# A change to a kernel

A Trainium2 kernel in Tile. Each change is traced through the code before it is run; then its result is given, and at the end why.

## The reference

~~~python
import numpy as np
import jax
import jax.numpy as jnp
def _softmax(x, axis=-1):
    return jax.nn.softmax(x, axis=axis)
def _gelu(x):
    return jax.nn.gelu(x, approximate=True)
def _silu(x):
    return jax.nn.silu(x)
def _sigmoid(x):
    return jax.nn.sigmoid(x)
def _layernorm(x, axis=-1, eps=1e-5):
    m = jnp.mean(x, axis=axis, keepdims=True)
    v = jnp.var(x, axis=axis, keepdims=True)
    return (x - m) / jnp.sqrt(v + eps)
def _scatter_add(tgt, idx, src, axis=0):
    return tgt.at[idx].add(src)
def _segment_sum(src, seg, n):
    return jax.ops.segment_sum(src, seg, n)
kernel_name = 'mk_adj_resnorm_d2_adj_256_4917a7'
def setup_inputs(seed: int = 0):
    np.random.seed(seed)
    _w = jnp.asarray
    def _rec_inputs():
        import jax
        import jax.numpy as jnp
        _gk = jax.random.key(seed)
        x = -0.0002928 + 1 * jax.random.normal(jax.random.fold_in(_gk, 1), (8, 2048, 256), jnp.float32)
        _a = jax.random.bernoulli(jax.random.fold_in(_gk, 2), 0.00390625, (2048, 2048))
        _a = jnp.logical_or(_a, jnp.swapaxes(_a, -1, -2))
        _a = jnp.logical_or(_a, jnp.eye(2048, dtype=bool))
        adj = _a.astype(jnp.int32)
        return x, adj
    x, adj = _rec_inputs()
    def _L0_gnn_setup():
        import jax, jax.numpy as jnp
        import numpy as np
        ALPHA = 0.2
        NEG_INF = -1000000000000.0
        key = jax.random.key(seed)
        k1, k2, k3, k4, k5 = jax.random.split(key, 5)
        B, N, C_in, C_out = (8, 2048, 256, 256)
        inp = jax.random.normal(k1, (B, N, C_in), dtype=jnp.float32)
        adj = jax.random.randint(k2, (N, N), 0, 2, dtype=jnp.int32)
        limit = 1.414 * np.sqrt(6.0 / (C_in + C_out))
        W1 = jax.random.uniform(k3, (C_in, C_out), jnp.float32, -limit, limit)
        W2 = jax.random.uniform(k4, (C_in, C_out), jnp.float32, -limit, limit)
        W3 = jax.random.uniform(k5, (C_in, C_out), jnp.float32, -limit, limit)
        return {'inp': inp, 'adj': adj, 'W1': W1, 'W2': W2, 'W3': W3}
    _L0_gnn_all = _L0_gnn_setup()
    _L0_gnn_in = {k: v for k, v in _L0_gnn_all.items() if k in ('W1', 'W2', 'W3', )}
    del _L0_gnn_all
    def _L1_gnn_setup():
        import jax, jax.numpy as jnp
        import numpy as np
        IN_DIM = 256
        OUT_DIM = 64
        NUM_HEADS = 4
        ALPHA = 0.2
        NEG_INF = -9000000000000000.0
        key = jax.random.key(seed)
        k1, k2, k3, k4 = jax.random.split(key, 4)
        B, N = (4, 2048)
        h = jax.random.normal(k1, (B, N, IN_DIM), dtype=jnp.float32)
        adj = jax.random.randint(k2, (N, N), 0, 2, dtype=jnp.int32)
        W = jax.random.normal(k3, (IN_DIM, NUM_HEADS * OUT_DIM), dtype=jnp.float32) * (1.0 / np.sqrt(IN_DIM))
        a = jax.random.normal(k4, (2 * OUT_DIM,), dtype=jnp.float32) * (1.0 / np.sqrt(2 * OUT_DIM))
        return {'h': h, 'adj': adj, 'W': W, 'a': a}
    _L1_gnn_all = _L1_gnn_setup()
    _L1_gnn_in = {k: v for k, v in _L1_gnn_all.items() if k in ('W', 'a', )}
    del _L1_gnn_all
    return {
        "x": x,
        "adj": adj,
        "L0_gnn_W1": _L0_gnn_in["W1"],
        "L0_gnn_W2": _L0_gnn_in["W2"],
        "L0_gnn_W3": _L0_gnn_in["W3"],
        "L1_gnn_W": _L1_gnn_in["W"],
        "L1_gnn_a": _L1_gnn_in["a"],
    }
def reference(x, adj, L0_gnn_W1, L0_gnn_W2, L0_gnn_W3, L1_gnn_W, L1_gnn_a):
    import jax
    import jax.numpy as jnp
    def _L0_gnn_ref(inp, adj, W1, W2, W3):
        import jax, jax.numpy as jnp
        import numpy as np
        ALPHA = 0.2
        NEG_INF = -1000000000000.0
        h1 = jnp.einsum('bnc,cd->bnd', inp, W1)
        h2 = jnp.einsum('bnc,cd->bnd', inp, W2)
        h3 = jnp.einsum('bnc,cd->bnd', inp, W3)
        e = jnp.einsum('bnd,bmd->bnm', h1, h2)
        e = jax.nn.leaky_relu(e, ALPHA)
        e = jnp.where(adj[None, :, :] > 0, e, NEG_INF)
        attention = jax.nn.softmax(e, axis=-1)
        h_prime = jnp.einsum('bnm,bmd->bnd', attention, h3)
        return jax.nn.relu(h_prime)
    def _L1_gnn_ref(h, adj, W, a):
        import jax, jax.numpy as jnp
        import numpy as np
        IN_DIM = 256
        OUT_DIM = 64
        NUM_HEADS = 4
        ALPHA = 0.2
        NEG_INF = -9000000000000000.0
        B, N, _ = h.shape
        H, D = (NUM_HEADS, OUT_DIM)
        q = (h @ W).reshape(B, N, H, D)
        a_src, a_dst = (a[:D], a[D:])
        e_src = jnp.einsum('bnhd,d->bnh', q, a_src)
        e_dst = jnp.einsum('bnhd,d->bnh', q, a_dst)
        e = e_src[:, :, None, :] + e_dst[:, None, :, :]
        e = jnp.where(e >= 0, e, ALPHA * e)
        mask = (adj > 0)[None, :, :, None]
        e = jnp.where(mask, e, NEG_INF)
        attn = jax.nn.softmax(e, axis=2)
        h_prime = jnp.einsum('bijh,bjhd->bihd', attn, q)
        return jax.nn.elu(h_prime.reshape(B, N, H * D))
    x = _layernorm(x + _L0_gnn_ref(x, adj, L0_gnn_W1, L0_gnn_W2, L0_gnn_W3), axis=-1)
    x = _layernorm(x + _L1_gnn_ref(x, adj, L1_gnn_W, L1_gnn_a), axis=-1)
    return x
_drawn_inputs = setup_inputs
def setup_inputs(seed=0):
    import zlib
    import numpy as np
    out = dict(_drawn_inputs(seed))
    spreads = {}
    factors = {}
    for name, (base, spread) in spreads.items():
        noise = np.random.default_rng([zlib.crc32(name.encode()), seed]).standard_normal(out[name].shape)
        drawn = base * np.exp(spread * noise) if base else spread * noise
        out[name] = jnp.asarray(drawn.astype(out[name].dtype))
    for name, factor in factors.items():
        out[name] = (out[name] * factor).astype(out[name].dtype)
    return out
~~~

## The kernel

This version passes the check below.

~~~python
from collections import deque
from contextlib import ExitStack
import concourse.bass as bass
import concourse.tile as tile
from concourse import mybir
from concourse.bass import ts
from concourse.masks import make_identity
from concourse._compat import with_exitstack
F32 = mybir.dt.float32
BF16 = mybir.dt.bfloat16
I32 = mybir.dt.int32
I16 = mybir.dt.int16
I8 = mybir.dt.int8
AF = mybir.ActivationFunctionType
ALU = mybir.AluOpType
AX = mybir.AxisListType
PSUM = bass.MemoryType.PSUM
AT = bass.IndirectOffsetOnAxis
P = 128
ALPHA = 0.2
EPS = 1e-5
H = 4
D = 64
MASKED = -127.0
DOWN = 2.0**-60
UP = 2.0**60
LOWEST = -3.0e38
SLOTS = (38, 24, 23, 21, 20, 19, 19, 18, 17, 17, 16, 15, 15, 14, 13, 12)
CHUNK = 2
RING = 16
LEAD = 5
class Weights:
    def __init__(self, nc, const, tmp, ps_tile, w1, w2, w3, wq, a, C, tag):
        KC = C // P
        self.ident = const.tile([P, P], F32, tag="ident", name=f"{tag}ident")
        make_identity(nc, self.ident)
        self.mhalf = const.tile([P, 1], F32, tag="mhalf", name=f"{tag}mhalf")
        nc.gpsimd.memset(self.mhalf, -0.5)
        self.w3 = const.tile([P, KC, C], F32, tag="w3", name=f"{tag}w3_sb")
        self.wqs = const.tile([P, KC, C + 2 * H], F32, tag="wqs", name=f"{tag}wqs")
        self.A = const.tile([P, KC, C], F32, tag="A", name=f"{tag}A")
        a_bc = const.tile([P, 2 * D], F32, tag="a_bc", name=f"{tag}a_bc")
        w12 = tmp.tile([P, 2, KC, C], F32, tag="t", name=f"{tag}w12")
        wT = tmp.tile([P, 2, KC, C], F32, tag="t", name=f"{tag}wT")
        for t, src in ((w12[:, 0], w1), (w12[:, 1], w2), (self.w3, w3)):
            nc.scalar.dma_start(t, src.rearrange("(k p) d -> p k d", p=P))
        nc.scalar.dma_start(self.wqs[:, :, :C], wq.rearrange("(k p) d -> p k d", p=P))
        nc.scalar.dma_start(a_bc, a.rearrange("(o d) -> o d", o=1).to_broadcast([P, 2 * D]))
        for i in range(2):
            pt = ps_tile(f"{tag}ps_w{i}")
            ptv = pt[:, : KC * C].rearrange("p (k d) -> p k d", k=KC)
            for kd in range(KC):
                for kc in range(KC):
                    nc.tensor.transpose(
                        ptv[:, kd, ts(kc, P)], w12[:, i, kc, ts(kd, P)], self.ident
                    )
            nc.vector.tensor_copy(wT[:, i], ptv)
        pa = ps_tile(f"{tag}ps_A")
        for kc in range(KC):
            for kd in range(KC):
                nc.tensor.matmul(
                    pa[:, ts(kc, C)],
                    lhsT=wT[:, 0, kd, ts(kc, P)],
                    rhs=wT[:, 1, kd, :],
                    start=(kd == 0),
                    stop=(kd == KC - 1),
                )
        nc.vector.tensor_copy(self.A, pa[:, : KC * C].rearrange("p (k d) -> p k d", k=KC))
        for k in range(KC):
            for j in range(2):
                prod = tmp.tile([P, H, D], F32, tag="t", name=f"{tag}wa_{k}_{j}")
                nc.vector.tensor_tensor(
                    prod,
                    self.wqs[:, k, :C].rearrange("p (h d) -> p h d", h=H),
                    a_bc[:, ts(j, D)].unsqueeze(1).to_broadcast([P, H, D]),
                    ALU.mult,
                )
                nc.vector.tensor_reduce(
                    self.wqs[:, k, C + j * H : C + (j + 1) * H], prod, AX.X, ALU.add
                )
    def rows_of(self, nc, const, j, C):
        self.wd = const.tile([P, C // P, P], F32, tag="wd", name="wd")
        nc.gpsimd.memset(self.wd, 0.0)
        for k in range(C // P):
            nc.vector.tensor_copy(
                self.wd[:, k, :].rearrange("p (h r) -> p h r", h=H)[:, :, 0],
                self.wqs[:, k, C + j * H : C + (j + 1) * H],
            )
@with_exitstack
def fast_path(
    ctx: ExitStack,
    tc: tile.TileContext,
    x: bass.AP,
    adj: bass.AP,
    w1: bass.AP,
    w2: bass.AP,
    w3: bass.AP,
    wq: bass.AP,
    a: bass.AP,
    out: bass.AP,
    flag: bass.AP,
):
    nc = tc.nc
    B, N, C = x.shape
    NT = N // P
    KC = C // P
    HB = B // 2
    HC = HB * C
    HG = HB * H
    HW = HC // 2
    QW = HW + HG // 2
    offs = [sum(SLOTS[:t]) for t in range(NT)]
    total = sum(SLOTS)
    const = ctx.enter_context(tc.tile_pool(name="const", bufs=1))
    ring = ctx.enter_context(tc.tile_pool(name="ring", bufs=RING))
    xop = ctx.enter_context(tc.tile_pool(name="xown", bufs=2))
    xrp = ctx.enter_context(tc.tile_pool(name="xres", bufs=4))
    gp = ctx.enter_context(tc.tile_pool(name="g", bufs=2))
    wp = ctx.enter_context(tc.tile_pool(name="wide", bufs=4))
    hsp = ctx.enter_context(tc.tile_pool(name="hs", bufs=2))
    ep = ctx.enter_context(tc.tile_pool(name="e", bufs=3))
    sp = ctx.enter_context(tc.tile_pool(name="small", bufs=4))
    ps = ctx.enter_context(tc.tile_pool(name="ps", bufs=4, space=PSUM))
    psa = ctx.enter_context(tc.tile_pool(name="psa", bufs=4, space=PSUM))
    def ps_tile(name):
        return ps.tile([P, 512], F32, tag="ps", name=name)
    def acc_tile(name):
        return psa.tile([P, 512], F32, tag="acc", name=name)
    def ring_tile(name):
        return ring.tile([P, CHUNK * 2 * QW], F32, tag="ring", name=name)
    def wide_tile(name):
        return wp.tile([P, 2 * QW], F32, tag="t", name=name)
    def gather(dst, table, index):
        nc.gpsimd.indirect_dma_start(
            out=dst, out_offset=None, in_=table, in_offset=AT(ap=index, axis=0)
        )
    def scatter(group, table, index, src):
        nc.gpsimd.engine_nop()
        ins = nc.gpsimd.indirect_dma_start(
            out=table, out_offset=AT(ap=index, axis=0), in_=src, in_offset=None
        )
        tc.declare_no_dep(ins.ins, group=group, reason="no row is written twice")
        tc.add_to_no_dep_group(group, ins.ins)
    xg = [tc.dram_tile([N, HC], F32, name=f"xg_{h}") for h in range(2)]
    edges = tc.dram_tile([N, N], F32, name="edges")
    x1s = [tc.dram_tile([N, HC], F32, name=f"x1s_{h}") for h in range(2)]
    qg = [tc.dram_tile([N, 2 * QW], F32, name=f"qg_{h}") for h in range(2)]
    own_d = [tc.dram_tile([N, HG], F32, name=f"own_{h}") for h in range(2)]
    meta_d = tc.dram_tile([N, 64], I32, name="meta_d")
    w = Weights(nc, const, wp, ps_tile, w1, w2, w3, wq, a, C, "")
    ident = w.ident
    adjs = []
    for it in range(NT):
        r = ring_tile(f"adj_{it}")[:, :N]
        nc.sync.dma_start(r.bitcast(I32), adj[ts(it, P), :])
        adjs.append(r)
    count = wp.tile([P, N], I16, tag="t", name="count")
    nc.gpsimd.iota(count, pattern=[[1, N]], base=1, channel_multiplier=0)
    ids = const.tile([P, NT], F32, tag="ids", name="ids")
    nc.gpsimd.iota(
        ids, pattern=[[P, NT]], base=0, channel_multiplier=1, allow_small_or_imprecise_dtypes=True
    )
    meta = hsp.tile([P, NT, 64], I32, tag="hs", name="meta")
    nc.gpsimd.memset(meta, 0)
    cap = const.tile([P, NT], F32, tag="cap", name="cap")
    for t in range(NT):
        nc.gpsimd.memset(cap[:, t : t + 1], float(SLOTS[t]))
    ones = const.tile([P, P], F32, tag="ones", name="ones")
    nc.gpsimd.memset(ones, 1.0)
    deg = const.tile([P, NT], F32, tag="deg", name="deg")
    junk = hsp.tile([P, N], BF16, tag="hs", name="junk")
    for it in range(NT):
        v = adjs[it]
        nc.vector.scalar_tensor_tensor(v, v.bitcast(I32), 0.0, count, ALU.is_gt, ALU.mult)
        nc.scalar.activation(junk, v, AF.Sign, accum_out=deg[:, it : it + 1])
        nc.sync.dma_start(edges[ts(it, P), :], v)
    for b in range(HB):
        nc.sync.dma_start(xg[0][:, ts(b, C)], x[b])
    key = const.tile([P, NT], F32, tag="key", name="key")
    nc.vector.scalar_tensor_tensor(key, deg, float(N), ids, ALU.mult, ALU.subtract)
    nkey = const.tile([P, NT], F32, tag="nkey", name="nkey")
    nc.vector.tensor_scalar_mul(nkey, key, -1.0)
    spread = ring_tile("spread")[:, :N]
    keys = ring_tile("keys")[:, :N]
    for c in range(NT // 4):
        nc.vector.tensor_tensor(
            spread[:, ts(c, 512)].rearrange("p (t n) -> p t n", t=4),
            ident.unsqueeze(1).to_broadcast([P, 4, P]),
            key[:, ts(c, 4)].unsqueeze(2).to_broadcast([P, 4, P]),
            ALU.mult,
        )
        pk = ps_tile(f"ps_key_{c}")
        nc.tensor.matmul(pk, lhsT=ones, rhs=spread[:, ts(c, 512)], start=True, stop=True)
        nc.scalar.copy(keys[:, ts(c, 512)], pk)
    rank = const.tile([P, NT], F32, tag="rank", name="rank")
    ranki = const.tile([P, NT], I32, tag="ranki", name="ranki")
    sign = const.tile([P, NT // 2], F32, tag="sign", name="sign")
    nc.vector.tensor_copy(meta[:, :, 0], ids)
    nc.vector.tensor_copy(meta[:, :, 1], deg)
    junk1 = ring_tile("junk1")[:, :N]
    for it in range(NT):
        if it % 2 == 0:
            nc.vector.tensor_scalar(
                junk1, keys, key[:, it : it + 1], 0.0, ALU.is_gt, ALU.add,
                accum_out=rank[:, it : it + 1],
            )
            continue
        i = it // 2
        nc.scalar.activation(
            junk, keys, AF.Sign, bias=nkey[:, it : it + 1], accum_out=sign[:, i : i + 1]
        )
        nc.vector.tensor_scalar(
            rank[:, it : it + 1], sign[:, i : i + 1], 0.5, 0.5 * (N - 1), ALU.mult, ALU.add
        )
        nc.vector.tensor_copy(ranki[:, it - 1 : it + 1], rank[:, it - 1 : it + 1])
        for j in (it - 1, it):
            scatter("meta", meta_d[:, :], ranki[:, j : j + 1], meta[:, j, :])
    metas = wp.tile([P, NT, 64], I32, tag="t", name="metas")
    nc.sync.dma_start(metas, meta_d.rearrange("(t p) n -> p t n", p=P))
    order = const.tile([P, NT], I32, tag="order", name="order")
    nc.vector.tensor_copy(order, metas[:, :, 0])
    degs = const.tile([P, NT], F32, tag="degs", name="degs")
    nc.vector.tensor_copy(degs, metas[:, :, 1])
    orderR = const.tile([P, NT, 2], I32, tag="orderR", name="orderR")
    orderP = const.tile([P, NT, 2], I32, tag="orderP", name="orderP")
    oidx = const.tile([P, 2, 2, NT, 2], I32, tag="oidx", name="oidx")
    cofs = const.tile([P, 1], F32, tag="cofs", name="cofs")
    idx = const.tile([P, total], I32, tag="idx", name="idx")
    idx2 = const.tile([P, 2, SLOTS[0]], I32, tag="idx2", name="idx2")
    neg = const.tile([P, total], F32, tag="neg", name="neg")
    high = const.tile([P, 1], F32, tag="high", name="high")
    nc.vector.tensor_scalar(high, ids[:, 0:1], 63.5, None, ALU.is_gt)
    nc.vector.tensor_scalar_mul(cofs, high, 2.0 * N)
    meta_r = meta_d.rearrange("(t r p) n -> p t r n", r=2, p=64)
    for c in range(2):
        nc.sync.dma_start(orderR[64 * c : 64 * c + 64], meta_r[:, :, :, 0])
    nc.vector.tensor_scalar(orderP, orderR, 2.0, high, ALU.mult, ALU.add)
    def checks():
        worst = wide_tile("worst")[:, :P]
        nc.gpsimd.memset(worst, 0.0)
        bad = const.tile([P, 2 * NT], F32, tag="bad", name="bad")
        nc.vector.tensor_tensor(bad[:, :NT], degs, cap, ALU.is_gt)
        nc.vector.tensor_scalar(bad[:, NT:], degs, 0.5, None, ALU.is_lt)
        nc.vector.tensor_reduce(worst[:, 0:1], bad, AX.X, ALU.max)
        yield
        pb = ps_tile("ps_bad")
        nc.tensor.transpose(pb[:, :P], worst, ident)
        yield
        most = const.tile([P, 1], F32, tag="most", name="most")
        nc.vector.tensor_reduce(most[0:1, :], pb[0:1, :P], AX.X, ALU.max)
        nc.vector.tensor_copy(flag, most[0:1, :])
        yield
        for h in range(2):
            for j in range(2):
                nc.vector.tensor_scalar(
                    oidx[:, h, j], orderR, cofs, float((h * HB + j) * N), ALU.add, ALU.add
                )
    def layernorm(y, dst, name):
        st = sp.tile([P, HB, nc.vector.BN_STATS_DIM], F32, tag="st", name=f"st_{name}", bufs=2)
        mv = sp.tile([P, HB, nc.vector.BN_AGGR_DIM], F32, tag="mv", name=f"mv_{name}")
        for b in range(HB):
            nc.vector.bn_stats(st[:, b, :], y[:, b, :])
            nc.vector.bn_aggr(mv[:, b, :], st[:, b, :])
            if b % 2 == 1:
                yield
        rstd = sp.tile([P, HB], F32, tag="rstd", name=f"rstd_{name}")
        nc.gpsimd.tensor_scalar_add(rstd, mv[:, :, 1], EPS)
        nc.gpsimd.tensor_tensor(rstd, rstd, w.mhalf.to_broadcast([P, HB]), ALU.pow)
        yield
        nmr = sp.tile([P, HB], F32, tag="nmr", name=f"nmr_{name}")
        nc.vector.scalar_tensor_tensor(nmr, mv[:, :, 0], -1.0, rstd, ALU.mult, ALU.mult)
        yield
        for b in range(HB):
            nc.scalar.activation(
                dst[:, b, :], y[:, b, :], AF.Identity,
                bias=nmr[:, b : b + 1], scale=rstd[:, b : b + 1],
            )
            if b % 2 == 1:
                yield
    def transposed(src, name, dst):
        for i in range(2):
            pt = ps_tile(f"ps_t_{name}_{i}")
            for j in range(4):
                nc.tensor.transpose(pt[:, ts(j, P)], src[:, ts(4 * i + j, P)], ident)
            yield
            nc.scalar.copy(dst[:, ts(i, 512)], pt)
        yield
    def projected(srcT, weight, name, evict):
        for i in range(2):
            pp = ps_tile(f"ps_p_{name}_{i}")
            for j in range(2):
                for k in range(KC):
                    nc.tensor.matmul(
                        pp[:, ts(j, C)],
                        lhsT=srcT[:, ts((2 * i + j) * KC + k, P)],
                        rhs=weight[:, k, :],
                        start=(k == 0),
                        stop=(k == KC - 1),
                    )
            yield
            evict(i, pp)
        yield
    class Unit:
        def __init__(self, layer, h, t):
            self.layer, self.h, self.t = layer, h, t
            self.K = SLOTS[t]
            self.name = f"{layer}_{h}_{t}"
            wide = self.K <= RING * CHUNK * 3 // 4
            self.parts = [(0, HB, None)] if wide else [(2 * q, 2, q) for q in range(2)]
            self.chunks = [[] for _ in self.parts]
            self.p = [None] * len(self.parts)
            self.ready = False
    scored, tabled = [0], [0]
    evictions = deque()
    clock = [0]
    credits = [RING]
    jobs = deque()
    def chunk_job(u, i, c):
        b0, nb, q = u.parts[i]
        size = CHUNK * HB // nb
        n = min(size, u.K - c * size)
        r = ring_tile(f"s_{u.name}_{i}_{c}")
        table = (xg, qg)[u.layer][u.h]
        w_ = table.shape[1] * nb // HB
        rows = r[:, : size * w_].rearrange("p (s w) -> p s w", s=size)
        table = table[:, :] if q is None else table.rearrange("n (q c) -> (n q) c", q=2)
        for s in range(n):
            k = c * size + s
            o = offs[u.t] + k
            gather(rows[:, s, :], table, idx[:, o : o + 1] if q is None else idx2[:, q, k : k + 1])
        u.chunks[i].append((rows, n, clock[0]))
    def pump():
        while jobs and credits[0] > 0 and jobs[0][0]():
            credits[0] -= 1
            jobs.popleft()[1]()
    listed = [False] * NT
    loaded = {}
    def list_job(t):
        r = ring_tile(f"nb_{t}")[:, :N]
        gather(r, edges[:, :], order[:, t : t + 1])
        loaded[t] = r
    def neighbours(t):
        K, o = SLOTS[t], offs[t]
        while t not in loaded:
            yield
        v = loaded[t]
        rounds = -(-K // 8)
        m = sp.tile([P, 40], F32, tag="m", name=f"m_{t}")
        for i in range(rounds):
            nc.vector.max(m[:, ts(i, 8)], v)
            yield
            if i + 1 < rounds:
                nc.vector.match_replace(v, m[:, ts(i, 8)], v, 0.0)
                yield
        credits[0] += 1
        nc.vector.tensor_scalar(idx[:, o : o + K], m[:, :K], 1.0, 0.0, ALU.subtract, ALU.max)
        nc.vector.tensor_scalar(neg[:, o : o + K], m[:, :K], 0.5, LOWEST, ALU.is_lt, ALU.mult)
        if t == 0:
            for q in range(2):
                nc.vector.tensor_scalar(
                    idx2[:, q, :], idx[:, :K], 2.0, float(q), ALU.mult, ALU.add
                )
        listed[t] = True
    def before0(u):
        xo = xop.tile([P, HC], F32, tag="xo", name=f"xo_{u.name}")
        gather(xo, xg[u.h][:, :], order[:, u.t : u.t + 1])
        u.xr = xrp.tile([P, 2, HW], F32, tag="xr", name=f"xr_{u.name}")
        for r in range(2):
            gather(
                u.xr[:, r, :],
                xg[u.h].rearrange("n (q c) -> (n q) c", q=2),
                orderP[:, u.t, r : r + 1],
            )
        for _ in range(4):
            yield
        xT = wide_tile(f"xT_{u.name}")
        yield from transposed(xo, f"x_{u.name}", xT)
        while scored[0] < u.index - 1:
            yield
        u.g = gp.tile([P, HC], F32, tag="g", name=f"g_{u.name}")
        yield from projected(
            xT, w.A, f"g_{u.name}", lambda i, pp: nc.scalar.copy(u.g[:, ts(i, 512)], pp)
        )
        u.ready = True
    def logits0(u):
        while not u.ready:
            yield 0
        for i, (b0, nb, q) in enumerate(u.parts):
            n, K, o = f"{u.name}_{i}", u.K, offs[u.t]
            size = CHUNK * HB // nb
            e = ep.tile([P, nb, K], F32, tag="e", name=f"e_{n}")
            for k in range(K):
                c, s = divmod(k, size)
                while len(u.chunks[i]) <= c:
                    yield 0
                while clock[0] < u.chunks[i][c][2] + 3:
                    yield 0
                rows = u.chunks[i][c][0]
                for b in range(nb):
                    jt = sp.tile([P, C], BF16, tag="j", name=f"j_{n}_{k}_{b}", bufs=1)
                    nc.vector.tensor_tensor_reduce(
                        out=jt,
                        in0=rows[:, s, ts(b, C)],
                        in1=u.g[:, ts(b0 + b, C)],
                        scale=1.0,
                        scalar=0.0,
                        op0=ALU.mult,
                        op1=ALU.add,
                        accum_out=e[:, b, k : k + 1],
                    )
                yield nb / HB
            p = e
            wide = [P, nb, K]
            nc.vector.scalar_tensor_tensor(p, e, ALPHA, e, ALU.mult, ALU.max)
            nc.vector.tensor_tensor(
                p, p, neg[:, o : o + K].unsqueeze(1).to_broadcast(wide), ALU.add
            )
            m = sp.tile([P, nb], F32, tag="m0", name=f"m0_{n}")
            nc.vector.tensor_reduce(m, p, AX.X, ALU.max)
            nc.vector.tensor_tensor(p, p, m.unsqueeze(2).to_broadcast(wide), ALU.subtract)
            nc.scalar.activation(p, p, AF.Exp)
            yield 0
            sm = sp.tile([P, nb], F32, tag="s0", name=f"s0_{n}")
            nc.vector.tensor_reduce(sm, p, AX.X, ALU.add)
            nc.vector.reciprocal(sm, sm)
            nc.vector.tensor_tensor(p, p, sm.unsqueeze(2).to_broadcast(wide), ALU.mult)
            u.p[i] = p
            yield 0
    def add_slot(u, acc, i, k, rows, s):
        b0, nb, q = u.parts[i]
        w_ = (HW, QW)[u.layer]
        for c in range(2) if q is None else (q,):
            for r in range(2):
                rr = slice(64 * r, 64 * r + 64)
                nc.tensor.matmul(
                    acc[r][64 * c : 64 * c + 64, :],
                    lhsT=ident[rr, rr],
                    rhs=rows[rr, s, (c - b0 // 2) * w_ : (c - b0 // 2) * w_ + HW],
                    start=(k == 0),
                    stop=(k == u.K - 1),
                    tile_position=(64 * r, 64 * c),
                )
    def sums0(u):
        acc = None
        for i, (b0, nb, q) in enumerate(u.parts):
            while u.p[i] is None:
                yield 0
            size = CHUNK * HB // nb
            if acc is None:
                acc = [acc_tile(f"acc_{u.name}_{r}") for r in range(2)]
            for k in range(u.K):
                c, s = divmod(k, size)
                rows, n, _ = u.chunks[i][c]
                for b in range(nb):
                    v = rows[:, s, ts(b, C)]
                    nc.scalar.activation(v, v, AF.Copy, scale=u.p[i][:, b, k : k + 1])
                while evictions:
                    evictions.popleft()()
                add_slot(u, acc, i, k, rows, s)
                if s == n - 1:
                    credits[0] += 1
                yield nb / HB
        def evict():
            u.hs = hsp.tile([P, HC], F32, tag="hs", name=f"hs_{u.name}")
            for r in range(2):
                nc.scalar.copy(u.hs[:, ts(r, HW)], acc[r])
        evictions.append(evict)
    def after0(u):
        h, t, n = u.h, u.t, u.name
        while evictions:
            evictions.popleft()()
        hs = u.hs
        hT = wide_tile(f"hT_{n}")
        yield from transposed(hs, f"h_{n}", hT)
        y = wide_tile(f"y0_{n}")[:, :HC]
        def residual(i, pp):
            nc.vector.scalar_tensor_tensor(
                y[:, ts(i, 512)], pp, 0.0, u.xr[:, i, :], ALU.max, ALU.add
            )
        yield from projected(hT, w.w3, f"h_{n}", residual)
        yb = y.rearrange("p (b c) -> p b c", b=HB)
        yield from layernorm(yb, yb, n)
        nc.sync.dma_start(x1s[h][ts(t, P), :], y)
        x1T = wide_tile(f"x1T_{n}")
        yield from transposed(y, f"x1_{n}", x1T)
        qrow = wide_tile(f"q_{n}").rearrange("p (r w) -> p r w", r=2)
        so = sp.tile([P, 2, HG // 2], F32, tag="so", name=f"so_{n}", bufs=2)
        for i in range(HB):
            r, j = divmod(i, 2)
            pq = ps_tile(f"ps_q_{n}_{i}")
            for k in range(KC):
                nc.tensor.matmul(
                    pq[:, : C + 2 * H],
                    lhsT=x1T[:, ts(i * KC + k, P)],
                    rhs=w.wqs[:, k, :],
                    start=(k == 0),
                    stop=(k == KC - 1),
                )
            yield
            nc.scalar.copy(qrow[:, r, ts(j, C)], pq[:, :C])
            nc.vector.tensor_copy(so[:, r, ts(j, H)], pq[:, C : C + H])
            nc.vector.tensor_copy(
                qrow[:, r, HW + j * H : HW + (j + 1) * H], pq[:, C + H : C + 2 * H]
            )
            if j == 1:
                yield
                scatter(
                    f"q{h}",
                    qg[h].rearrange("n (q c) -> (n q) c", q=2),
                    orderP[:, t, r : r + 1],
                    qrow[:, r, :],
                )
        for c in range(2):
            nc.sync.dma_start(
                own_d[h][ts(t, P), ts(c, HG // 2)].rearrange("(r p) g -> p r g", r=2),
                so[64 * c : 64 * c + 64],
            )
    def before1(u):
        h, t = u.h, u.t
        u.xr = xrp.tile([P, 2, HW], F32, tag="xr", name=f"xr_{u.name}")
        nc.sync.dma_start(u.xr.rearrange("p r c -> p (r c)"), x1s[h][ts(t, P), :])
        u.own = sp.tile([P, HG], F32, tag="own", name=f"own_{u.name}")
        nc.sync.dma_start(u.own, own_d[h][ts(t, P), :])
        u.ready = True
        yield
    def logits1(u):
        while not u.ready:
            yield 0
        K, o = u.K, offs[u.t]
        for i, (b0, nb, q) in enumerate(u.parts):
            n = f"{u.name}_{i}"
            size = CHUNK * HB // nb
            nh = nb // 2
            groups = nb * H
            wide = [P, K, groups]
            so = u.own[:, b0 * H : b0 * H + groups].rearrange("p (c g) -> p c g", c=nh)
            e = ep.tile(wide, F32, tag="e", name=f"e_{n}")
            for c in range(-(-K // size)):
                while len(u.chunks[i]) <= c:
                    yield 0
                while clock[0] < u.chunks[i][c][2] + 5:
                    yield 0
                rows, ns, _ = u.chunks[i][c]
                nc.vector.tensor_tensor(
                    e[:, c * size : c * size + ns, :].rearrange("p s (c g) -> p s c g", c=nh),
                    rows[:, :ns, :].rearrange("p s (c w) -> p s c w", c=nh)[:, :, :, HW:],
                    so.unsqueeze(1).to_broadcast([P, ns, nh, HG // 2]),
                    ALU.add,
                )
                yield ns * nb / HB
            p = e
            nc.vector.scalar_tensor_tensor(p, e, ALPHA, e, ALU.mult, ALU.max)
            nc.vector.tensor_tensor(
                p, p, neg[:, o : o + K].unsqueeze(2).to_broadcast(wide), ALU.add
            )
            yield 0
            m = sp.tile([P, HG], F32, tag="m1", name=f"m1_{n}")[:, :groups]
            nc.vector.tensor_reduce(m, p.rearrange("p k c -> p c k"), AX.X, ALU.max)
            nc.vector.tensor_tensor(p, p, m.unsqueeze(1).to_broadcast(wide), ALU.subtract)
            nc.scalar.activation(p, p, AF.Exp)
            yield 0
            yield 0
            sm = sp.tile([P, HG], F32, tag="s1", name=f"s1_{n}")[:, :groups]
            nc.vector.tensor_reduce(sm, p.rearrange("p k c -> p c k"), AX.X, ALU.add)
            nc.vector.reciprocal(sm, sm)
            pw = ps_tile(f"p_{n}")[:, : K * groups].rearrange("p (k c) -> p k c", k=K)
            nc.vector.tensor_tensor(pw, p, sm.unsqueeze(1).to_broadcast(wide), ALU.mult)
            u.p[i] = pw
            yield 0
    def sums1(u):
        acc = None
        while evictions:
            evictions.popleft()()
        for i, (b0, nb, q) in enumerate(u.parts):
            while u.p[i] is None:
                yield 0
            size = CHUNK * HB // nb
            nh = nb // 2
            if acc is None:
                acc = [acc_tile(f"acc_{u.name}_{r}") for r in range(2)]
            for c in range(-(-u.K // size)):
                rows, n, _ = u.chunks[i][c]
                k0 = c * size
                v = rows[:, :n, :].rearrange("p s (c w) -> p (s c) w", c=nh)
                v = v[:, :, :HW].rearrange("p a (g d) -> p a g d", d=D)
                pv = u.p[i][:, k0 : k0 + n, :].rearrange("p k (c g) -> p (k c) g", c=nh)
                nc.vector.tensor_tensor(
                    v, v, pv.unsqueeze(3).to_broadcast([P, n * nh, HG // 2, D]), ALU.mult
                )
                for s in range(n):
                    add_slot(u, acc, i, k0 + s, rows, s)
                    if s == n - 1:
                        credits[0] += 1
                    yield nb / HB
        u.acc = acc
    def after1(u):
        h, t, n = u.h, u.t, u.name
        ex = wide_tile(f"ex_{n}")[:, :HC]
        for r in range(2):
            nc.scalar.activation(ex[:, ts(r, HW)], u.acc[r], AF.Exp)
        nc.scalar.activation(ex, ex, AF.Relu, bias=ones[:, 0:1], scale=-1.0)
        yield
        yield
        y = u.xr.rearrange("p r c -> p (r c)")
        nc.vector.tensor_tensor(y, y, ex, ALU.subtract)
        yield
        for r in range(2):
            nc.vector.scalar_tensor_tensor(
                u.xr[:, r, :], u.acc[r], 0.0, u.xr[:, r, :], ALU.max, ALU.add
            )
        yield
        o = wide_tile(f"o_{n}")[:, :HC].rearrange("p (b c) -> p b c", b=HB)
        yield from layernorm(y.rearrange("p (b c) -> p b c", b=HB), o, n)
        for r in range(2):
            for j in range(2):
                scatter(
                    "out",
                    out.rearrange("b n c -> (b n) c"),
                    oidx[:, h, j, t, r : r + 1],
                    o[:, 2 * r + j, :],
                )
            yield
    up = list(range(NT))[::-1]
    units = [Unit(0, h, t) for h in range(2) for t in up]
    units += [Unit(1, 0, t) for t in up] + [Unit(1, 1, t) for t in up[::-1]]
    for j, u in enumerate(units):
        if j == 0:
            for t in up[:3]:
                jobs.append((lambda: True, lambda t=t: list_job(t)))
        elif j + 2 < NT:
            t = up[j + 2]
            jobs.append((lambda: True, lambda t=t: list_job(t)))
        for i, (b0, nb, q) in enumerate(u.parts):
            size = CHUNK * HB // nb
            for c in range(-(-u.K // size)):
                jobs.append(
                    (
                        lambda u=u: listed[u.t] and (u.layer == 0 or tabled[0] >= NT * (u.h + 1)),
                        lambda u=u, i=i, c=c: chunk_job(u, i, c),
                    )
                )
    for j, u in enumerate(units):
        u.index = j
    before = (before0, before1)
    logits = (logits0, logits1)
    sums = (sums0, sums1)
    after = (after0, after1)
    ahead = [0.0]
    def all_logits():
        for u in units:
            yield from logits[u.layer](u)
            scored[0] += 1
    def finish(u):
        yield from after[u.layer](u)
        if u.layer == 0:
            tabled[0] += 1
    stream = all_logits()
    queues = [deque() for _ in range(3)]
    starts, ends, lists = queues
    def tick(limit):
        pump()
        for _ in range(2):
            if ahead[0] < limit:
                ahead[0] += next(stream, 0)
        for queue in queues:
            for _ in range(min(len(queue), 2)):
                if queue and next(queue[0], queue) is queue:
                    queue.popleft()
        clock[0] += 1
    for t in up[:3]:
        lists.append(neighbours(t))
    for u in units[:2]:
        starts.append(before[u.layer](u))
    ends.append(checks())
    for j, u in enumerate(units):
        if j + 2 < len(units):
            v = units[j + 2]
            starts.append(before[v.layer](v))
        if 0 < j and j + 2 < NT:
            lists.append(neighbours(up[j + 2]))
        while len(ends) > 1:
            tick(0)
        if 2 <= j < 10:
            b, half = divmod(j - 2, 2)
            n = ts(half, N // 2)
            nc.sync.dma_start(xg[1][n, ts(b, C)], x[HB + b, n])
        left = float(u.K)
        for share in sums[u.layer](u):
            ahead[0] -= share
            left -= share
            tick(left + units[min(j + 1, len(units) - 1)].K + LEAD)
        ends.append(finish(u))
    while any(queues):
        tick(0)
@with_exitstack
def general_path(
    ctx: ExitStack,
    tc: tile.TileContext,
    x: bass.AP,
    adj: bass.AP,
    w1: bass.AP,
    w2: bass.AP,
    w3: bass.AP,
    wq: bass.AP,
    a: bass.AP,
    out: bass.AP,
):
    nc = tc.nc
    B, N, C = x.shape
    NT = N // P
    KC = C // P
    NCH = N // 512
    const = ctx.enter_context(tc.tile_pool(name="gconst", bufs=1))
    maskp = ctx.enter_context(tc.tile_pool(name="gmask", bufs=1))
    xp = ctx.enter_context(tc.tile_pool(name="gxrow", bufs=NT))
    widep = ctx.enter_context(tc.tile_pool(name="gwide", bufs=2 * H))
    valp = ctx.enter_context(tc.tile_pool(name="gval", bufs=1))
    tp = ctx.enter_context(tc.tile_pool(name="gt", bufs=4))
    ptp = ctx.enter_context(tc.tile_pool(name="gpT", bufs=2))
    ep = ctx.enter_context(tc.tile_pool(name="gepi", bufs=2))
    sp = ctx.enter_context(tc.tile_pool(name="gsmall", bufs=8))
    ps = ctx.enter_context(tc.tile_pool(name="gps", bufs=3, space=PSUM))
    psa = ctx.enter_context(tc.tile_pool(name="gpsa", bufs=2, space=PSUM))
    def ps_tile(name):
        return ps.tile([P, 1024], F32, tag="ps", name=name)
    def wide_tile(name):
        return widep.tile([P, N], F32, tag="wide", name=name)
    w = Weights(nc, const, tp, ps_tile, w1, w2, w3, wq, a, C, "g")
    w.rows_of(nc, const, 1, C)
    ident = w.ident
    mask = maskp.tile([P, NT, N], I8, tag="mask", name="gmask")
    for it in range(NT):
        t = tp.tile([P, N], I32, tag="t", name=f"gadj_{it}")
        nc.scalar.dma_start(t, adj[ts(it, P), :])
        nc.vector.tensor_scalar(mask[:, it, :], t, 0.0, MASKED, ALU.is_le, ALU.mult)
    def batch(b):
        xrows = []
        for it in range(NT):
            t = xp.tile([P, C], F32, tag="x", name=f"gx_{it}")
            nc.sync.dma_start(t, x[b, ts(it, P), :])
            xrows.append(t)
        def transpose_rows(dst, name):
            for g in range(NT // 4):
                pt = ps_tile(f"gps_x_{name}_{g}").rearrange("p (k n) -> p k n", k=KC)
                for j in range(4):
                    for k in range(KC):
                        nc.tensor.transpose(
                            pt[:, k, ts(j, P)], xrows[4 * g + j][:, ts(k, P)], ident
                        )
                nc.vector.tensor_copy(dst[0][:, ts(g, 512)], pt[:, 0, :])
                nc.scalar.copy(dst[1][:, ts(g, 512)], pt[:, 1, :])
        def transpose_p(t, name):
            pT = ptp.tile([P, NT, P], F32, tag="pT", name=f"gpT_{name}")
            for half in range(2):
                pt = ps_tile(f"gps_t_{name}_{half}").rearrange("p (j n) -> p j n", n=P)
                for j in range(8):
                    nc.tensor.transpose(pt[:, j, :], t[:, ts(half * 8 + j, P)], ident)
                nc.scalar.copy(pT[:, ts(half, 8), :], pt)
            return pT
        def masked_max(t, it, name):
            mx = sp.tile([P, 1], F32, tag="mx", name=f"gmx_{name}")
            nc.vector.tensor_tensor_reduce(
                out=t,
                in0=mask[:, it, :],
                in1=t,
                scale=UP,
                scalar=LOWEST,
                op0=ALU.add,
                op1=ALU.max,
                accum_out=mx,
            )
            nm = sp.tile([P, 1], F32, tag="nm", name=f"gnm_{name}")
            nc.vector.tensor_scalar_mul(nm, mx, -1.0)
            return nm
        def layernorm(y, dst, name):
            st = sp.tile([P, nc.vector.BN_STATS_DIM], F32, tag="st", name=f"gst_{name}")
            nc.vector.bn_stats(st, y)
            mv = sp.tile([P, nc.vector.BN_AGGR_DIM], F32, tag="mv", name=f"gmv_{name}")
            nc.vector.bn_aggr(mv, st)
            rstd = sp.tile([P, 1], F32, tag="rstd", name=f"grstd_{name}")
            nc.gpsimd.tensor_scalar_add(rstd, mv[:, 1:2], EPS)
            nc.gpsimd.tensor_tensor(rstd, rstd, w.mhalf, ALU.pow)
            nc.vector.tensor_scalar(dst, y, mv[:, 0:1], rstd, ALU.subtract, ALU.mult)
        xT = [wide_tile(f"gxT_{k}") for k in range(KC)]
        transpose_rows(xT, "0")
        gT = [wide_tile(f"ggT_{k}") for k in range(KC)]
        for k2 in range(KC):
            for c2 in range(NCH // 2):
                pg = ps_tile(f"gps_g_{k2}_{c2}")
                for j in range(2):
                    for k in range(KC):
                        nc.tensor.matmul(
                            pg[:, ts(j, 512)],
                            lhsT=w.A[:, k, ts(k2, P)],
                            rhs=xT[k][:, ts(2 * c2 + j, 512)],
                            start=(k == 0),
                            stop=(k == KC - 1),
                        )
                nc.scalar.copy(gT[k2][:, ts(c2, 1024)], pg)
        h3 = valp.tile([P, NT, C], F32, tag="val", name="gh3")
        for g in range(NT // 4):
            ph = ps_tile(f"gps_h_{g}").rearrange("p (j d) -> p j d", d=C)
            for j in range(4):
                for k in range(KC):
                    nc.tensor.matmul(
                        ph[:, j, :],
                        lhsT=xT[k][:, ts(4 * g + j, P)],
                        rhs=w.w3[:, k, :],
                        start=(k == 0),
                        stop=(k == KC - 1),
                    )
            nc.scalar.copy(h3[:, ts(g, 4), :], ph)
        for it in range(NT):
            t = tp.tile([P, N], F32, tag="t", name=f"gt0_{it}")
            for half in range(2):
                pe = ps_tile(f"gps_e_{it}_{half}")
                for j in range(2):
                    for k in range(KC):
                        nc.tensor.matmul(
                            pe[:, ts(j, 512)],
                            lhsT=gT[k][:, ts(it, P)],
                            rhs=xT[k][:, ts(2 * half + j, 512)],
                            start=(k == 0),
                            stop=(k == KC - 1),
                        )
                nc.scalar.mul(t[:, ts(half, 1024)], pe, DOWN)
            nc.vector.scalar_tensor_tensor(t, t, ALPHA, t, ALU.mult, ALU.max)
            nm = masked_max(t, it, f"0_{it}")
            sm = sp.tile([P, 1], F32, tag="sm0", name=f"gsm0_{it}")
            nc.scalar.activation(t, t, AF.Exp, bias=nm, accum_out=sm)
            pT = transpose_p(t, f"0_{it}")
            acc = psa.tile([P, 512], F32, tag="acc", name=f"gacc0_{it}")[:, :C]
            for j in range(NT):
                nc.tensor.matmul(
                    acc, lhsT=pT[:, j, :], rhs=h3[:, j, :], start=(j == 0), stop=(j == NT - 1)
                )
            rs = sp.tile([P, 1], F32, tag="rs0", name=f"grs0_{it}")
            nc.vector.reciprocal(rs, sm)
            u = ep.tile([P, C], F32, tag="u", name=f"gu0_{it}")
            nc.scalar.activation(u, acc, AF.Relu, scale=rs)
            y = ep.tile([P, C], F32, tag="y", name=f"gy0_{it}")
            nc.vector.tensor_tensor(y, u, xrows[it], ALU.add)
            layernorm(y, xrows[it], f"0_{it}")
        xT = [wide_tile(f"gx1T_{k}") for k in range(KC)]
        transpose_rows(xT, "1")
        dT = tp.tile([P, N], F32, tag="t", name="gdT")
        for c2 in range(NCH // 2):
            pd = ps_tile(f"gps_d_{c2}")
            for j in range(2):
                for k in range(KC):
                    nc.tensor.matmul(
                        pd[:, ts(j, 512)],
                        lhsT=w.wd[:, k, :],
                        rhs=xT[k][:, ts(2 * c2 + j, 512)],
                        start=(k == 0),
                        stop=(k == KC - 1),
                    )
            nc.scalar.mul(dT[:, ts(c2, 1024)], pd, DOWN)
        q = valp.tile([P, NT, C], F32, tag="val", name="gq")
        s = sp.tile([P, NT, H], F32, tag="s", name="gs", bufs=1)
        for g in range(NT // 2):
            pq = ps_tile(f"gps_q_{g}").rearrange("p (j d) -> p j d", j=2)
            for j in range(2):
                for k in range(KC):
                    nc.tensor.matmul(
                        pq[:, j, : C + H],
                        lhsT=xT[k][:, ts(2 * g + j, P)],
                        rhs=w.wqs[:, k, : C + H],
                        start=(k == 0),
                        stop=(k == KC - 1),
                    )
            nc.vector.tensor_scalar_mul(
                s[:, ts(g, 2), :], pq[:, :, C : C + H], (1.0 - ALPHA) * DOWN
            )
            nc.scalar.copy(q[:, ts(g, 2), :], pq[:, :, :C])
        d1, d2 = [], []
        for h in range(H):
            d1.append(wide_tile(f"gd1_{h}"))
            nc.gpsimd.partition_broadcast(d1[h], dT[32 * h : 32 * h + 1, :])
            d2.append(wide_tile(f"gd2_{h}"))
            nc.vector.tensor_scalar_mul(d2[h], d1[h], ALPHA)
        for it in range(NT):
            sm = sp.tile([P, H], F32, tag="sm1", name=f"gsm1_{it}")
            acc = psa.tile([P, 512], F32, tag="acc", name=f"gacc1_{it}")[:, :C]
            for h in range(H):
                t = tp.tile([P, N], F32, tag="t", name=f"gt1_{it}_{h}")
                nc.vector.scalar_tensor_tensor(
                    t, d1[h], s[:, it, h : h + 1], d2[h], ALU.add, ALU.max
                )
                nm = masked_max(t, it, f"1_{it}_{h}")
                nc.scalar.activation(t, t, AF.Exp, bias=nm, accum_out=sm[:, h : h + 1])
                pT = transpose_p(t, f"1_{it}_{h}")
                for j in range(NT):
                    nc.tensor.matmul(
                        acc[:, ts(h, D)],
                        lhsT=pT[:, j, :],
                        rhs=q[:, j, ts(h, D)],
                        start=(j == 0),
                        stop=(j == NT - 1),
                    )
            rs = sp.tile([P, H], F32, tag="rs1", name=f"grs1_{it}")
            nc.vector.reciprocal(rs, sm)
            u = ep.tile([P, C], F32, tag="u", name=f"gu1_{it}")
            nc.vector.tensor_tensor(
                u.rearrange("p (h d) -> p h d", h=H),
                acc.rearrange("p (h d) -> p h d", h=H),
                rs.unsqueeze(2).to_broadcast([P, H, D]),
                ALU.mult,
            )
            n = ep.tile([P, C], F32, tag="n", name=f"gn_{it}")
            nc.vector.tensor_scalar_min(n, u, 0.0)
            nc.scalar.activation(n, n, AF.Exp)
            y = ep.tile([P, C], F32, tag="y", name=f"gy1_{it}")
            nc.vector.scalar_tensor_tensor(y, n, -1.0, xrows[it], ALU.add, ALU.add)
            nc.vector.scalar_tensor_tensor(y, u, 0.0, y, ALU.max, ALU.add)
            layernorm(y, xrows[it], f"1_{it}")
            nc.sync.dma_start(out[b, ts(it, P), :], xrows[it])
    with tc.For_i(0, B, 1) as b:
        batch(b)
@with_exitstack
def kernel_body(
    ctx: ExitStack,
    tc: tile.TileContext,
    x: bass.AP,
    adj: bass.AP,
    w1: bass.AP,
    w2: bass.AP,
    w3: bass.AP,
    wq: bass.AP,
    a: bass.AP,
    out: bass.AP,
):
    nc = tc.nc
    flagp = ctx.enter_context(tc.tile_pool(name="flag", bufs=1))
    flag = flagp.tile([1, 1], I32, tag="flag", name="flag")
    fast_path(tc, x, adj, w1, w2, w3, wq, a, out, flag)
    again = nc.values_load(
        flag, min_val=0, max_val=1, skip_runtime_bounds_check_because="a comparison gave it"
    )
    with tc.If(again > 0):
        general_path(tc, x, adj, w1, w2, w3, wq, a, out)
_INS = ["x", "adj", "L0_gnn_W1", "L0_gnn_W2", "L0_gnn_W3", "L1_gnn_W", "L1_gnn_a"]
def kernel(**inputs):
    import numpy as _np
    import concourse.bacc as _bacc
    import concourse.tile as _tile
    from concourse import mybir as _mybir
    from concourse.bass_utils import run_bass_kernel_spmd as _run
    nc = _bacc.Bacc("TRN2", target_bir_lowering=False, num_devices=1)
    arrays, args = {}, []
    for name in _INS:
        v = _np.ascontiguousarray(inputs[name])
        arrays[f"in_{name}_dram"] = v
        args.append(
            nc.dram_tensor(
                f"in_{name}_dram", v.shape, _mybir.dt.from_np(v.dtype), kind="ExternalInput"
            ).ap()
        )
    shape = tuple(inputs["x"].shape)
    args.append(nc.dram_tensor("out_0_dram", shape, F32, kind="ExternalOutput").ap())
    with _tile.TileContext(nc) as tc:
        kernel_body(tc, *args)
    r = _run(nc, [arrays], core_ids=[0])
    return r.results[0]["out_0_dram"]
~~~

## The check

Each version is built for the chip and then run in the instruction-level simulator with its race detector on. The run must end, and the outputs must be finite and agree with the reference within bounds. A version can fail by a data race, a semaphore race, a deadlock, NaN or inf, wrong values, a read of memory that it has not written, or a refusal by the build. The simulator fills memory that was never written with NaN and refuses most reads of bytes that still belong to an earlier tile. Tile gives a tile its slot at its first write; tiles of one tag take their slots in the order in which the code first writes them, while other ready work may be reordered; a deadlock over slots is found when the kernel is built.

## Change 1, to the kernel above

~~~diff
--- before.py
+++ after.py
@@ -29,6 +29,7 @@
 CHUNK = 2
 RING = 16
 LEAD = 5
+FAR = float(2**16)
 class Weights:
     def __init__(self, nc, const, tmp, ps_tile, w1, w2, w3, wq, a, C, tag):
         KC = C // P
@@ -132,7 +133,8 @@
         return wp.tile([P, 2 * QW], F32, tag="t", name=name)
     def gather(dst, table, index):
         nc.gpsimd.indirect_dma_start(
-            out=dst, out_offset=None, in_=table, in_offset=AT(ap=index, axis=0)
+            out=dst, out_offset=None, in_=table, in_offset=AT(ap=index, axis=0),
+            bounds_check=table.shape[0] - 1, oob_is_err=False,
         )
     def scatter(group, table, index, src):
         nc.gpsimd.engine_nop()
@@ -151,7 +153,9 @@
     ident = w.ident
     adjs = []
     for it in range(NT):
-        r = ring_tile(f"adj_{it}")[:, :N]
+        r = ring_tile(f"adj_{it}")
+        nc.gpsimd.memset(r[:, N:], 0.0)
+        r = r[:, :N]
         nc.sync.dma_start(r.bitcast(I32), adj[ts(it, P), :])
         adjs.append(r)
     count = wp.tile([P, N], I16, tag="t", name="count")
@@ -353,8 +357,12 @@
                 nc.vector.match_replace(v, m[:, ts(i, 8)], v, 0.0)
                 yield
         credits[0] += 1
-        nc.vector.tensor_scalar(idx[:, o : o + K], m[:, :K], 1.0, 0.0, ALU.subtract, ALU.max)
         nc.vector.tensor_scalar(neg[:, o : o + K], m[:, :K], 0.5, LOWEST, ALU.is_lt, ALU.mult)
+        far = sp.tile([P, 40], F32, tag="far", name=f"far_{t}", bufs=2)[:, :K]
+        nc.vector.tensor_scalar(far, m[:, :K], 0.5, FAR, ALU.is_lt, ALU.mult)
+        nc.vector.scalar_tensor_tensor(
+            idx[:, o : o + K], m[:, :K], 1.0, far, ALU.subtract, ALU.add
+        )
         if t == 0:
             for q in range(2):
                 nc.vector.tensor_scalar(
~~~

### Trace

1. The hunks, in order.
 - Hunk 1 adds the constant `FAR` = 65536.0.
 - Hunk 2 adds `bounds_check=table.shape[0] - 1, oob_is_err=False` to every `gather`.
 - Hunk 3 adds a Pool memset of `r[:, N:]`, columns 2048 to 2079 of each `adj_` tile, tag `ring`.
 - Hunk 4 writes `neg` first. It adds `far` (pool `small`, tag `far`, [P, 40] F32, 2 buffers) and writes `idx` as (m - 1) + far, where it used max(m - 1, 0).

2. Index values. `m` holds the K largest entries of an edge row. A real neighbour is 1 to 2048, and a missing one is 0. For m = 2048, far = 0 and idx = 2047. For m = 1, idx = 0. For m = 0, far = 65536 and idx = 65535. All of these are exact in fp32, which the Vector engine computes in. For t = 0, `idx2` is 2·65535 + q = 131070 or 131071. Every real index is in range and every padding index lies beyond the table.

3. Bounds. `chunk_job` passes a table of N = 2048 rows when `q is None`, so the limit is 2047. Otherwise the view `"n (q c) -> (n q) c"` has 4096 rows and the limit is 4095. In `before0`, `orderP` is 2·order + high, at most 4095, against the same 4096-row view. `list_job` uses `order`, at most 2047. None of these other gathers loses a row. Only the padding slots of `chunk_job` are dropped, partition by partition.

4. Does `far` arrive in time, and is it legal? It is written by the Vector instruction just before the one that reads it, both are Tile-tracked, and `idx` is written before `listed[t] = True`. The operands are SBUF fp32 with partition start 0 and an int32 SBUF output, as before. Two buffers suffice because each `far` is used up by the very next instruction.

5. Does the space still fit? Ring is 16·8320 = 133120. xown is 8192, xres 16384, g 8192, wide 16640, hs 8192, and e 3·1536 = 4608. These sum to 195328. Const, with total = 301 slots, comes to 11976, which gives 207304. Small came to about 2624 before, so 209928. Rounding small tiles to 32 bytes adds under 500. `far` adds 2·160 = 320. The total is about 210.7 thousand against about 208 KiB, so it fits with about 2 KB spare.

6. The memset. Columns 2048 to 2079 and the DMA's `[:, :N]` do not overlap, and Tile orders both against the slot's release. There are 16 `adj_` tiles over `RING = 16` slots, so each slot gets one memset and one full load. After that every byte of the ring has been written once. No byte of a ring slot can still hold the NaN of memory that was never written.

7. What do the dropped rows hold? Take the first unit, t = 15, K = 12, h = 0: `wide` is true, so there is one part with chunks of 2 slots. `chunk_job` makes a new ring tile `s_0_0_15_0_0` and its only writers before the first score read are the two `gather` calls into `rows[:, s, :]`. A partition whose node has degree below k + 1 has index 65535 there, and with `oob_is_err=False` the copy for that partition is skipped. Those bytes keep what the slot's previous tile left: `adj_`, `spread`, `keys`, `junk1`, `nb_` or an earlier chunk.

8. Are there such partitions? Degrees vary within and between the 128-node groups, while `SLOTS` is a fixed cap per group. The flag must see deg ≤ cap everywhere, so any node below its cap has padding. For t = 0 the cap is 38 and for t = 1 it is 24. An average degree near 17, with the nodes sorted by rank, leaves many nodes under the cap in every group. Padding partitions are therefore certain.

9. Are they read? In layer 0, `logits0` runs `tensor_tensor_reduce` with `in0=rows[:, s, ts(b, C)]` over all 128 partitions, for every k below K. `sums0` then scales `v` in place, and `add_slot` feeds `rows[rr, s, ...]` to matmuls. In layer 1 the scores read `rows[:, :ns]` columns from HW, and columns 2048 to 2079 of a skipped partition can come from the memset made for the `adj_` tile. No line writes a dropped partition of the new tile before the first of these reads.

10. Would the arithmetic survive? Stale values are finite: counts to 2048, keys near 1e5, x rows, scaled rows. The dot product is finite, `neg` adds -3e38, and Exp gives 0. Then 0 times a finite stale value is 0 in both layers. Each node has its own self edge, so the maximum is a real one. On numbers alone the result would match the reference, and neither NaN nor a wrong value follows.

11. The remaining question is ownership. The check refuses most reads of bytes that still belong to an earlier tile. The skipped partitions were last written under an earlier tile of tag `ring`, and `tensor_tensor_reduce` reads them as part of `s_0_0_15_0_0`. The memset in hunk 3 removes never-written bytes only. It belongs to the `adj_` tiles, so it gives no ownership to the chunk tiles. Whether the simulator credits an indirect DMA with its whole destination is not visible in the printed lines. Taken by bytes actually written, the read is refused.

12. Order and races. The stale writes precede the slot's release, and Tile orders the gather and the Vector read after that, so nothing is left unordered. The number of jobs, credits and ticks is unchanged, so no new wait cycle appears.

13. Weighing. Indices, bounds, space and masked arithmetic all close. The one open fault is the read of ring rows that the skipped gather did not write, met at the first scored unit with a padding slot, on every schedule. The forecast is a refusal for reading another tile's leftover data, with some chance of a pass if the gather's full destination counts as written, since the numbers themselves come out right.

Verdict before the run: it reads memory that it has not written, or goes out of bounds (chance of passing: 36 in 100).

### Result

The version passed the check. It also gave the right result on a Trainium2 chip.

## Why change 1 passed

A near version produced NaN or inf:

~~~text
NonfiniteError: s_1_0_15_0_2_17117 has 16 nan elements, 0.390625%
~~~

From that version to this one:

~~~diff
--- before.py
+++ after.py
@@ -154,5 +154,7 @@
     adjs = []
     for it in range(NT):
-        r = ring_tile(f"adj_{it}")[:, :N]
+        r = ring_tile(f"adj_{it}")
+        nc.gpsimd.memset(r[:, N:], 0.0)
+        r = r[:, :N]
         nc.sync.dma_start(r.bitcast(I32), adj[ts(it, P), :])
         adjs.append(r)
~~~

The weak place is a padding slot: `idx` becomes 65535, `bounds_check` drops that partition's row, and the kernel still reads it. What remains must be finite, because `neg` and the zero weight cancel finite data only.

Each of the 16 ring slots first holds an `adj_` tile, which the DMA fills to column 2047. Layer 0 rows total 2048 columns too, for both `size` 2 and `size` 4. Only layer 1 reaches columns 2048 to 2079, since `CHUNK * 2 * QW` is 2080. `nc.gpsimd.memset(r[:, N:], 0.0)` covers exactly these.

The near version lacks that line. Its message names `s_1_0_15_0_2`: layer 1, h 0, t 15, chunk 2. The score read there has 128·2·2·8 = 4096 elements, and 16 are 0.390625%. In slot 1 the last score columns are 2072 to 2079, eight per partition, so 16 NaN are likely two partitions whose row was dropped.

The rule comes from the code and the message: a dropped gather row leaves the old bytes, so every byte of the ring must be finite beforehand.

The trace in hindsight. Step 11 went wrong: "Taken by bytes actually written, the read is refused." It assumed that ownership of a ring slot passes byte by byte as data lands. The gather's `out=dst` names the whole of `rows[:, s, :]` in the new tile, so those bytes are the new tile's once it is issued, dropped rows included. The near version bears this out: its message is a NaN count in layer 1, met after all the stale padding of layer 0 for h 0 had been read without refusal.

The diff pointed the same way. A memset of only `r[:, N:]`, made under the old `adj_` tiles, makes sense only if stale bytes may be read and just columns 2048 to 2079 had no writer. Step 13 rests its forecast of a refusal on the same error, though it leaves some chance of a pass; the read it describes does happen "on every schedule", but it is allowed. Steps 6, 9 and 10 were right, though none noted that layer 0 stops at column 2047.

To carry over. When a gather may drop out-of-range rows into a reused ring, list which columns each earlier use of the slot really writes against the widest later read, and check that the stale values are finite and cancelled by the mask and a zero weight.
